# A change to a kernel

A Trainium2 kernel in raw Bass. Each change is traced through the code before it is run; then its result is given, and at the end why.

## The kernel

This version passes the check below. Parts that the changes do not touch are left out, as marked.

~~~python
from contextlib import ExitStack
import concourse.bass as bass
from concourse import mybir
ALU = mybir.AluOpType
ACT = mybir.ActivationFunctionType
F32 = mybir.dt.float32
BF16 = mybir.dt.bfloat16
F16 = mybir.dt.float16
I32 = mybir.dt.int32
U32 = mybir.dt.uint32
AX_X = mybir.AxisListType.X
P = 128
TILES = 32
D = 256
KC = D // P
# ... lines 16 to 18 left out
G = 4
GT = G * P
GROUPS = TILES // G
LN_EPS = 1e-5
class Tally:
    def __init__(self, sem, turn, per):
        self.sem, self.base, self.per, self.n = sem, turn * per, per, 0
# ... lines 26 to 28 left out
    def wait(self, eng):
        eng.wait_ge(self.sem, self.base + self.n)
    def close(self):
# ... lines 32 to 44 stand in the diff
    def wait(self, eng):
        eng.wait_ge(self.loaded, 16 * len(self.sources))
    def free(self):
        self.stack.close()
class Ring:
    def __init__(self, name, sem, banks, uses):
        assert len(uses) % len(banks) == 0
        self.banks, self.uses = banks, uses
        self.n_banks, self.per = len(banks), len(uses)
        self.full = sem(name + "_full")
        self.taken = [sem(f"{name}_taken{b}") for b in range(len(banks))]
        self.at = {u: n for n, u in enumerate(uses)}
    def bank(self, use):
        return self.banks[self.at[use] % self.n_banks]
    def start_empty(self, eng):
        for s in self.taken:
            eng.sem_inc(s, 1)
    def skip(self, eng, use):
        eng.sem_inc(self.full, 1)
        eng.sem_inc(self.taken[self.at[use] % self.n_banks], 1)
# ... lines 65 to 67 left out
    def wait_full(self, eng, turn, use):
        eng.wait_ge(self.full, turn * self.per + self.at[use] + 1)
# ... lines 70 to 73 left out
    def wait_taken(self, eng, turn, use):
        n = self.at[use]
        eng.wait_ge(self.taken[n % self.n_banks], turn * (self.per // self.n_banks) + n // self.n_banks + 2)
# ... lines 77 to 84 left out
def finish_rows(dve, keep, link, t, bst):
    link.wait(dve)
    link.inc(dve.bn_stats(bst[:, :], keep["X"][:, t, :]))
    link.wait(dve)
    link.inc(dve.bn_aggr(keep["MV"][:, t, :], bst[:, :]))
def groups(eng, group):
    for g in range(GROUPS):
# ... lines 92 to 98 stand in the diff
        def sem(name):
            return keep["semaphore"](f"{tag}_{name}")
        def bank(name):
            return ctx.enter_context(nc.psum_tensor(f"{tag}_ps_{name}", [P, 512], F32))
        X, MV, ident, marks = keep["X"], keep["MV"], keep["ident"], keep["marks"]
        wq, wk, wv, wo, bq, bk, bv, bo = (w.at[n] for n in ("wq", "wk", "wv", "wo", "bq", "bk", "bv", "bo"))
        rstd = sb("rstd", [P, TILES])
        nmr = sb("nmr", [P, TILES])
        bq4 = sb("bq4", [P, 2, KC])
        ones_h = sb("ones_h", [P, P], BF16)
# ... lines 109 to 117 stand in the diff
        xn = sb("xn", [P, G, D])
        xnT = sb("xnT", [P, KC, GT])
        kraw = sb("kraw", [P, 2, GT])
        qT = sb("qT", [P, 2, 2, KC, GT])
        kT = sb("kT", [P, 2, KC, GT])
# ... lines 123 to 126 left out
        rden = sb("rden", [P, D])
        oT = sb("oT", [P, 2, KC, P])
# ... lines 129 to 134 stand in the diff
        ps_m = bank("m")
        s_banks = [ps_s[:, r, :, :].rearrange("p c n -> p (c n)") for r in range(4)]
        ctx_loaded = [sem(f"ctx_loaded{s}") for s in range(2)]
        rstd_sq, rstd_ready, norm_ready = sem("rstd_sq"), sem("rstd_ready"), sem("norm_ready")
        bias_ready, bvw_ready, zero_ready = sem("bias_ready"), sem("bvw_ready"), sem("zero_ready")
        bo_full, bo_taken = sem("bo_full"), sem("bo_taken")
# ... lines 141 to 145 left out
        s_full, max_ready, p_ready = sem("s_full"), sem("max_ready"), sem("p_ready")
        t_full, t_taken = sem("t_full"), sem("t_taken")
# ... lines 148 to 153 stand in the diff
        def _(sp):
            def load(g):
                s = g % 2
# ... lines 157 to 166 stand in the diff
                sp.wait_ge(k_ready, KC * (g - 2) + KC)
                sp.wait_ge(delta_ready, g - 1)
                load(g)
        @block.scalar
        def _(act):
            def keys(g, c, src):
                n = g * KC + c
                act.wait_ge(k_full, n + 1)
# ... lines 175 to 181 stand in the diff
                                         scale=rstd[:, t:t + 1], bias=nmr[:, t:t + 1])
                ins.then_inc(xn_ready, 1)
# ... lines 184 to 187 left out
            def queries(g, s, c, src):
                act.wait_ge(q_full, g * KC + c + 1)
                for e in range(2):
                    ins = act.activation(qT[:, s, e, c, :], src, ACT.Identity, scale=marks[:, e:e + 1],
                                         bias=bq4[:, e, c:c + 1])
                ins.then_inc(q_taken, 1)
            def values(g, s, n, src):
                act.wait_ge(v_full, g * 2 + n + 1)
                pairs = v[:, s, n * HEADS:(n + 1) * HEADS, :].rearrange("p a (b e) -> p a b e", b=3)
                act.activation(pairs[:, :, 0:3:2, :], src.rearrange("p (a b e) -> p a b e", b=2, e=DK),
                               ACT.Copy).then_inc(v_taken, 1)
# ... lines 199 to 202 left out
            def outputs(t, parity):
# ... lines 204 to 206 left out
                act.activation(y[:, parity, :], ps_m[:, 0:D], ACT.Copy).then_inc(y_taken, 1)
            def group(g, s):
                more = not is_last(g)
                m = ps_m[:, :]
                for u in range(G):
# ... lines 212 to 230 left out
                        queries(g + 1, 1 - s, u - 1, m)
                    if more and u == 3:
# ... lines 233 to 257 stand in the diff
        @block.gpsimd
        def _(pool):
            def split(g, s):
# ... lines 261 to 267 stand in the diff
                    link.inc(pool.tensor_tensor(piece[:, 2 + n, :], piece[:, n, :],
                                                marks[:, 2 + n:3 + n].broadcast_to([P, GT]), ALU.mult))
                    pool.wait_ge(link.sem, link.base + link.n)
                    ins = pool.tensor_tensor(rest[:, :] if n == 0 else delta3[:, s, :], part, piece[:, 2 + n, :], ALU.add)
# ... lines 272 to 276 left out
            def keys(g, s, c):
                pool.wait_ge(k_taken, g * KC + c + 1)
                pool.tensor_tensor(kT[:, s, c, :], kraw[:, c % 2, :], tau[:, s, :], ALU.mult).then_inc(k_ready, 1)
            def rows(t, parity):
# ... lines 281 to 283 left out
                pool.tensor_tensor(tmp[:, parity:parity + 1, :], x,
                                   bo2[:, :].rearrange("p (a n) -> p a n", a=1), ALU.add).then_inc(tmp_ready, 1)
                pool.wait_ge(tmp_ready, t + 1)
                pool.wait_ge(y_taken, t + 1)
                pool.tensor_tensor(x, y[:, parity, :].rearrange("p (a n) -> p a n", a=1),
                                   tmp[:, parity:parity + 1, :], ALU.add).then_inc(x_ready, 1)
            def group(g, s):
                more = not is_last(g)
                for u in range(G):
# ... lines 293 to 295 left out
                    if not at_start(t, 2):
                        rows(t - 2, u % 2)
                    if more and u == 0:
# ... lines 299 to 304 stand in the diff
            pool.wait_ge(bo_taken, 1)
            groups(pool, group)
            for t in (TILES - 2, TILES - 1):
                rows(t, t % 2)
        @block.tensor
# ... lines 310 to 316 stand in the diff
                ins.then_inc(k_full, 1)
            def columns(g, n, dst):
                pe.wait_ge(xn_ready, g + 1)
                for u in (2 * n, 2 * n + 1):
                    for k in range(KC):
                        at = k * 256 + (u % 2) * P
                        ins = pe.transpose(dst[:, at:at + P], xn[:, u, k * P:(k + 1) * P], ident[:, :])
# ... lines 324 to 330 left out
            def values(s, n, dst):
                for u in range(2):
                    at = (2 * n + u) * P
                    for k in range(KC):
                        ins = pe.matmul(dst[:, u * D:(u + 1) * D], ctx_t[:, s, k, at:at + P], wv[:, k, :],
                                        start=(k == 0), stop=(k == KC - 1))
                ins.then_inc(v_full, 1)
# ... lines 338 to 418 left out
            def group(g, s):
                more = not is_last(g)
                m = ps_m[:, :]
                for u in range(G):
# ... lines 423 to 430 left out
                    if not at_start(t, 2):
# ... lines 432 to 437 left out
                        if integers and t == TOTALS_AT + 1:
                            pe.wait_ge(integers.mean_link, 1)
# ... lines 440 to 450 left out
                    if integers and t == TOTALS_AT:
                        after_second_filler(g, u)
                        integers.totals(pe, ps_m[:, D:D + 3])
# ... lines 454 to 456 left out
            pe.wait_ge(bvw_ready, 2)
# ... lines 458 to 472 stand in the diff
                output_rows(t, t % 2)
        @block.vector
        def _(dve):
# ... lines 476 to 488 left out
            def divide(t, parity):
                dve.wait_ge(o_full, t + 1)
                dve.reciprocal(rden[:, :], ps_o[:, D:2 * D]).then_inc(den_ready, 1)
# ... lines 492 to 501 left out
            def group(g, s):
                for u in range(G):
# ... lines 504 to 508 left out
                    if integers and t == TOTALS_AT:
# ... lines 510 to 534 stand in the diff
            for t in (TILES - 2, TILES - 1):
# ... lines 536 to 540 left out
class BitWeights:
    names = ("gate", "up", "down")
    def __init__(self, nc, keep, w):
        self.stack = ExitStack()
        self.w = w
        self.raw = [w.at[n] for n in self.names]
        def sb(name, shape, dt=F32):
            return self.stack.enter_context(nc.sbuf_tensor(f"bq_{name}", shape, dt, side="right"))
# ... lines 549 to 555 left out
        self.consts, self.sums_ready, self.summed = (
            keep["semaphore"]("bq_consts"), keep["semaphore"]("bq_sums_ready"), keep["semaphore"]("bq_summed"))
        self.mean_link, self.scales_ready = keep["semaphore"]("bq_mean_link"), keep["semaphore"]("bq_scales_ready")
        self.shifted, self.whole, self.clipped = (
            keep["semaphore"]("bq_shifted"), keep["semaphore"]("bq_whole"), keep["semaphore"]("bq_clipped"))
# ... lines 561 to 577 left out
    def scales(self, dve, src):
# ... lines 579 to 583 left out
        dve.reciprocal(self.wscale[:, :], self.wmean[:, 0:3]).then_inc(self.scales_ready, 1)
    def rounded(self, act, i):
        n, q = i // 8, i % 4
        at = slice(q * 512, (q + 1) * 512)
        r = self.raw[n][:, at]
        if i % 8 < 4:
            act.wait_ge(self.scales_ready, 1)
            act.activation(r, r, ACT.Identity, scale=self.wscale[:, n:n + 1], bias=self.shift[:, 0:1]).then_inc(
# ... lines 592 to 600 left out
    def free(self):
        self.stack.close()
TOKENS = TILES * P
EXPERTS = 8
CAPACITY = TOKENS // EXPERTS
SLOTS = CAPACITY // P
# ... lines 607 to 616 left out
def shared_ffn(nc, keep, w, probs, idx, row_dram, sum_dram, load_held, following):
    tag = "sh"
    ROUNDS = 15
    ET = EXPERTS * TILES
    PIECE = TILES // 2
    PIECES = 2 * EXPERTS
    with ExitStack() as ctx:
        def sb(name, shape, dt=F32):
            return ctx.enter_context(nc.sbuf_tensor(f"{tag}_{name}", shape, dt))
        def sem(name):
            return keep["semaphore"](f"{tag}_{name}")
        X, MV, ident = keep["X"], keep["MV"], keep["ident"]
        w1, w2, gate, b1, b2 = (w.at[n] for n in ("w1", "w2", "gate", "b1", "b2"))
        rstd = sb("rstd", [P, TILES])
# ... lines 631 to 639 left out
        before = sb("before", [P, P])
# ... lines 641 to 644 left out
        part = sb("part", [P, 1])
# ... lines 646 to 667 left out
        hi = sb("hi", [P, ET])
        lo = sb("lo", [P, ET], BF16)
# ... lines 670 to 674 left out
        banks = [ctx.enter_context(nc.psum_tensor(f"{tag}_ps{b}", [P, 512], F32)) for b in range(8)]
# ... lines 676 to 682 left out
        rstd_sq, rstd_done = sem("rstd_sq"), sem("rstd_done")
# ... lines 684 to 692 left out
        sum_v = sum_dram.rearrange("(t p) n -> p t n", p=P)
        block = ctx.enter_context(nc.Block())
# ... lines 695 to 718 left out
        def _(pool):
            pool.memset(ones[:, :], 1.0).then_inc(pool_link, 1)
            pool.memset(carry[:, :], 1.0).then_inc(pool_link, 1)
            pool.wait_ge(pool_link, 2)
            pool.affine_select(out=before[:, :], in_=ones[:, :], compare_op=ALU.is_gt, fill=0.0, base=0,
                               pattern=[[1, P]], channel_multiplier=-1).then_inc(consts, 1)
            pool.memset(carry[:, :].rearrange("p (e t) -> p e t", e=EXPERTS)[:, :, 0:1], 0.0).then_inc(consts, 1)
            pool.iota(iota_i[:, :], [[1, P]], base=0, channel_multiplier=0).then_inc(pool_link, 1)
            pool.iota(part_i[:, :], [[0, 1]], base=0, channel_multiplier=1).then_inc(pool_link, 1)
            pool.iota(tile_i[:, :], [[0, EXPERTS], [1, TILES]], base=0, channel_multiplier=0).then_inc(pool_link, 1)
            pool.wait_ge(pool_link, 5)
            pool.tensor_copy(iota[:, :], iota_i[:, :]).then_inc(consts, 1)
            pool.tensor_copy(iota_b[:, :], iota_i[:, :]).then_inc(consts, 1)
            pool.tensor_copy(part[:, :], part_i[:, :]).then_inc(consts, 1)
            pool.tensor_copy(tile_f[:, :], tile_i[:, :]).then_inc(consts, 1)
# ... lines 734 to 837 left out
            def norm(g):
                if g >= 2:
                    dve.wait_ge(row_stored[g % 2], g // 2 * 16)
                    first.wait_full(dve, g - 2, "xt1")
                for u in range(G):
                    t = g * G + u
                    dve.tensor_scalar(row[:, g % 2, u, :], X[:, t, :], MV[:, t, 0:1], rstd[:, t:t + 1], ALU.subtract,
                                      ALU.mult).then_inc(xn_ready, 1)
# ... lines 846 to 995 left out
def load_expert(sp, w, held, s, e):
    one = slice(e, e + 1)
    for name, src in (("w1", w["W1"].rearrange("e (k p) n -> p e k n", p=P)[:, one, :, :]),
                      ("w2", w["W2"].rearrange("e (k p) n -> p e k n", p=P)[:, one, :, :]),
# ... lines 1000 to 1006 stand in the diff
            return ctx.enter_context(nc.sbuf_tensor(f"{tag}_{name}", shape, dt))
        def sem(name):
            return keep["semaphore"](f"{tag}_{name}")
        X, MV, ident = keep["X"], keep["MV"], keep["ident"]
        w1, w2, b1, b2, w_loaded = held["w1"], held["w2"], held["b1"], held["b2"], held["loaded"]
        row = sb("row", [P, 2, SLOTS, ROW])
        score = sb("score", [P, 2, SLOTS])
# ... lines 1014 to 1045 stand in the diff
                pool.tensor_copy(tok[:, s:s + 1, :], idx[:, slice(e, e + 1), :]).then_inc(tok_ready, 1)
                pool.wait_ge(tok_ready, e + 1)
                for c in range(SLOTS):
                    pool.indirect_dma_start(out=row[:, s, c, :], out_offset=None, in_=row_dram[:, :],
                                            in_offset=bass.IndirectOffsetOnAxis(ap=tok[:, s, c:c + 1], axis=0),
                                            ).then_inc(gathered[s], 16)
            gather(0, 0)
            def turn(i, last):
                for s in range(2):
                    e = i * 2 + s
                    if not (last and s == 1):
                        gather(1 - s, e + 1)
                    pool.wait_ge(y_ready, e + 2)
                    for c in range(SLOTS):
# ... lines 1060 to 1067 stand in the diff
        def _(act):
            def columns(e):
# ... lines 1070 to 1074 left out
            def turn(i, last):
                for s in range(2):
                    e = i * 2 + s
                    act.wait_ge(w_loaded[s], i * 64 + 64)
                    for c in range(HCH):
                        main.wait_full(act, e, f"up{c}")
                        main.take(act.activation(hT[:, c, :], main.bank(f"up{c}")[:, :], ACT.Gelu_apprx_tanh,
                                                 bias=b1[:, s, c:c + 1]), f"up{c}")
# ... lines 1083 to 1127 left out
        def _(dve):
            dve.sem_inc(scores_out, 1)
            dve.sem_inc(y_ready, 1)
            dve.sem_inc(y_stored, 2)
            for i in range(0, EXPERTS // 2):
                for s in range(2):
                    e = i * 2 + s
                    dve.wait_ge(gathered[s], (i + 1) * 16 * SLOTS)
# ... lines 1136 to 1139 left out
                    dve.wait_ge(y_stored, e + 1)
                    for u in range(SLOTS):
                        main.wait_full(dve, e, f"y{u}")
                        main.take(dve.tensor_tensor(tmp[:, u, :], main.bank(f"y{u}")[:, 0:D], b2[:, s, :], ALU.add),
                                  f"y{u}")
                    dve.wait_ge(scores_out, e + 2)
                    for u in range(SLOTS):
# ... lines 1147 to 1160 stand in the diff
        def sb(name, shape, dt=F32):
            return ctx.enter_context(nc.sbuf_tensor(f"{tag}_{name}", shape, dt))
        def sem(name):
            return keep["semaphore"](f"{tag}_{name}")
        X, MV, ident = keep["X"], keep["MV"], keep["ident"]
        wmean = integers.wmean
# ... lines 1167 to 1170 left out
        rstd = sb("rstd", [P, TILES])
        nmr = sb("nmr", [P, TILES])
# ... lines 1173 to 1181 left out
        bst = sb("bst", [P, 6])
        banks = [ctx.enter_context(nc.psum_tensor(f"{tag}_ps{b}", [P, 512], F32)) for b in range(8)]
# ... lines 1184 to 1187 left out
        rstd_sq, setup = sem("rstd_sq"), sem("setup")
# ... lines 1189 to 1191 left out
        block = ctx.enter_context(nc.Block())
        @block.sync
        def _(sp):
            following.load(sp)
        @block.scalar
        def _(act):
            def norm(t):
                act.activation(xn[:, t % 2, :], X[:, t, :], ACT.Identity, scale=rstd[:, t:t + 1],
                               bias=nmr[:, t:t + 1]).then_inc(xn_ready, 1)
# ... lines 1201 to 1210 left out
            def h_rounded(t):
                act.wait_ge(asc_ready, t + 1)
                act.activation(hr[:, :], h[:, t % 2, :], ACT.Identity, scale=asc[:, t % 2, 1:2],
                               bias=shift[:, 0:1]).then_inc(hr_ready, 1)
# ... lines 1215 to 1365 left out
def windowed_attention(nc, keep, w, ctxT, following):
    tag = "wa"
    with ExitStack() as ctx:
        def sb(name, shape, dt=F32):
            return ctx.enter_context(nc.sbuf_tensor(f"{tag}_{name}", shape, dt))
        def sem(name):
            return keep["semaphore"](f"{tag}_{name}")
        X, MV, ident = keep["X"], keep["MV"], keep["ident"]
        waT, wc, pt, len_i = (w.at[n] for n in ("waT", "wc", "pt", "len"))
        first_key = sb("first_key", [P, TILES])
        last = sb("last", [P, TILES])
# ... lines 1377 to 1379 left out
        rstd = sb("rstd", [P, TILES])
        ctx_t = sb("ctx_t", [P, 2, KC, GT])
# ... lines 1382 to 1394 left out
        bst = sb("bst", [P, 6])
        banks = [ctx.enter_context(nc.psum_tensor(f"{tag}_ps{b}", [P, 512], F32)) for b in range(8)]
# ... lines 1397 to 1400 left out
        ctx_loaded = [sem(f"ctx_loaded{s}") for s in range(2)]
        pool_link, consts, rstd_sq, setup = sem("pool_link"), sem("consts"), sem("rstd_sq"), sem("setup")
# ... lines 1403 to 1406 left out
        block = ctx.enter_context(nc.Block())
        @block.sync
        def _(sp):
            for g in range(2):
                sp.dma_start(ctx_t[:, g, :, :], ctxT_v[:, :, g * GT:(g + 1) * GT]).then_inc(ctx_loaded[g], 16)
            following.load(sp)
            for g in range(2, GROUPS):
                cp.wait_full(sp, g - 2, "v1")
                sp.dma_start(ctx_t[:, g % 2, :, :], ctxT_v[:, :, g * GT:(g + 1) * GT]).then_inc(ctx_loaded[g % 2], 16)
        @block.gpsimd
        def _(pool):
            pool.iota(iota_i[:, :], [[1, P]], base=0, channel_multiplier=0).then_inc(pool_link, 1)
            pool.wait_ge(pool_link, 1)
            pool.tensor_copy(iota[:, :], iota_i[:, :]).then_inc(consts, 1)
# ... lines 1421 to 1561 left out
            def norm(g):
                if g >= 1:
                    xt.wait_full(dve, g - 1, "xt1")
                for u in range(G):
                    t = g * G + u
                    dve.tensor_scalar(xn[:, u:u + 1, :], X[:, t:t + 1, :], MV[:, t, 0:1],
                                      rstd[:, t:t + 1], ALU.subtract, ALU.mult).then_inc(xn_ready, 1)
# ... lines 1569 to 1646 left out
ECH = PK_EXPERTS // P
PICKS = PK_HEADS * PK_TOP
TB = 16
TP = TB // 2
# ... lines 1651 to 1653 left out
PAIRS = TILES // 2
UNITS = ECH // 2
def product_key_experts(nc, keep, w, experts_w, x_dram):
    tag = "pk"
    with ExitStack() as ctx:
        def sb(name, shape, dt=F32):
            return ctx.enter_context(nc.sbuf_tensor(f"{tag}_{name}", shape, dt))
        def sem(name):
            return keep["semaphore"](f"{tag}_{name}")
        X, MV, ident = keep["X"], keep["MV"], keep["ident"]
# ... lines 1664 to 1667 left out
        rstd = sb("rstd", [P, TILES])
# ... lines 1669 to 1693 left out
        rows = sb("rows", [P, 4, PICKS], F16)
# ... lines 1695 to 1703 left out
        bst = sb("bst", [P, 6])
# ... lines 1705 to 1717 left out
        rstd_sq, setup, xn_ready, stats = sem("rstd_sq"), sem("setup"), sem("xn_ready"), sem("stats")
# ... lines 1719 to 1732 left out
        block = ctx.enter_context(nc.Block())
        @block.sync
        def _(sp):
            for g in range(GROUPS):
                at = slice(g * G * D, (g + 1) * G * D)
                sp.dma_start(x_dram[:, at], X[:, g * G:(g + 1) * G, :].rearrange("p a n -> p (a n)")).then_inc(
                    x_stored[g], 16)
                if g == 1:
                    for dst, src in ((wq, w["wq"]), (keys, w["keys"]), (gamma[:, :], w["gamma"]),
                                     (beta[:, :], w["beta"])):
                        sp.dma_start(dst, src).then_inc(w_loaded, 16)
            for t in range(TILES):
                if t % G == 0:
                    sp.wait_ge(x_stored[t // G], 16)
                if t >= 2:
                    tail.wait_taken(sp, t - 2, "y")
                sp.dma_start(xo[:, t % 2, :], x_dram[:, t * D:(t + 1) * D]).then_inc(xo_loaded[t % 2], 16)
# ... lines 1750 to 1776 left out
            def norm(t):
                for k in range(KC):
                    ins = act.activation(xb[:, t % 2, k, :], XT[:, t // 2, k, t % 2 * P:(t % 2 + 1) * P], ACT.Identity,
                                         scale=bn[:, k, 0:1], bias=bn[:, k, 1:2])
                ins.then_inc(xb_ready, 1)
# ... lines 1782 to 1920 left out
            def norm(g):
                for u in range(G):
                    t = g * G + u
                    if g:
                        xt.wait_full(dve, g - 1, f"xt{u // 2}")
                    dve.tensor_scalar(xn[:, u, :], X[:, t, :], MV[:, t, 0:1], rstd[:, t:t + 1], ALU.subtract,
                                      ALU.mult).then_inc(xn_ready, 1)
# ... lines 1928 to 2080 left out
MOE = 8
def top2_experts(nc, keep, w, out):
    tag = "mo"
    with ExitStack() as ctx:
        def sb(name, shape, dt=F32):
            return ctx.enter_context(nc.sbuf_tensor(f"{tag}_{name}", shape, dt))
        def sem(name):
            return keep["semaphore"](f"{tag}_{name}")
        X, MV, ident = keep["X"], keep["MV"], keep["ident"]
# ... lines 2090 to 2092 left out
        rstd = sb("rstd", [P, TILES])
# ... lines 2094 to 2105 left out
        banks = [ctx.enter_context(nc.psum_tensor(f"{tag}_ps{b}", [P, 512], F32)) for b in range(8)]
# ... lines 2107 to 2110 left out
        rstd_sq = sem("rstd_sq")
# ... lines 2112 to 2120 left out
        block = ctx.enter_context(nc.Block())
        @block.sync
        def _(sp):
            for g in range(0, GROUPS):
                sp.wait_ge(acc_ready, g + 1)
                sp.dma_start(out_v[:, bass.ds(g * G, G), :], acc[:, 1, :, :]).then_inc(stored, 16)
            sp.wait_ge(stored, 16 * (GROUPS + 1))
        @block.gpsimd
        def _(pool):
            pool.iota(iota_i[:, :], [[1, MOE]], base=0, channel_multiplier=0).then_inc(pool_link, 1)
            pool.wait_ge(pool_link, 1)
            pool.tensor_copy(iota[:, :], iota_i[:, :]).then_inc(consts, 1)
# ... lines 2133 to 2191 left out
        def _(dve):
# ... lines 2193 to 2195 left out
            def norm(g):
                if not (isinstance(g, int) and g == 0):
                    first.wait_full(dve, g - 1, "xt1")
                for u in range(G):
                    t = g * G + u
                    dve.tensor_scalar(xn[:, u:u + 1, :], X[:, t:t + 1, :], MV[:, t, 0:1],
                                      rstd[:, t:t + 1], ALU.subtract, ALU.mult).then_inc(xn_ready, 1)
            def weights(g, s):
# ... lines 2204 to 2229 left out
                shape = [P, G, MOE]
# ... lines 2231 to 2241 left out
            def turn(g, s, more):
# ... lines 2243 to 2264 left out
                dve.sem_inc(acc_ready, 1)
# ... lines 2266 to 2269 left out
def build(nc, a, out):
    with ExitStack() as ctx:
        def sb(name, shape, dt=F32):
            return ctx.enter_context(nc.sbuf_tensor(name, shape, dt))
        keep = {"X": sb("X", [P, TILES, D]), "MV": sb("MV", [P, TILES, 2]), "ident": sb("ident", [P, P]),
                "eps": sb("eps", [P, 1]), "marks": sb("marks", [P, 4]), "tau": a["tau"], "delta": a["delta"]}
        X, MV, ident = keep["X"], keep["MV"], keep["ident"]
        in_use = []
        def semaphore(name):
            in_use.append(nc.alloc_semaphore(name))
            return in_use[-1]
        def clear_semaphores():
            nc.clear_and_free_semaphores(in_use)
            nc.all_engine_barrier()
            in_use.clear()
        keep["semaphore"] = semaphore
        def chunked(v):
            return v.rearrange("(k p) n -> p k n", p=P)
        def attention_weights(n):
            w = {k: a[f"L{n}_{k}"] for k in ("wq", "wk", "wv", "wo", "bq", "bk", "bv", "bo")}
            return Ahead(nc, f"a{n}", "left", [
# ... lines 2291 to 2313 stand in the diff
                pool.memset(keep["eps"][:, :], LN_EPS)
# ... lines 2315 to 2339 stand in the diff
            expert_w = {k: a[f"L0_{k}"] for k in ("W1", "W2", "b1", "b2")}
            held = {n: c2.enter_context(nc.sbuf_tensor(f"ro_{n}", shape, F32)) for n, shape in (
                ("w1", [P, 2, KC, HID]), ("w2", [P, 2, HCH, D]), ("b1", [P, 2, HCH]), ("b2", [P, 2, D]))}
            held["loaded"] = [semaphore(f"ro_w_loaded{s}") for s in range(2)]
            def load_held(sp, s):
# ... lines 2345 to 2357 stand in the diff
            ("pt", [P, TILES], F32, a["L2_pt"]), ("len", [P, TILES], I32, a["L2_len"])])
# ... lines 2359 to 2364 stand in the diff
        windowed_attention(nc, keep, win_w, a["ctxT"], experts_w)
        win_w.free()
        clear_semaphores()
# ... lines 2368 to 2370 left out
            "beta": a["L2_beta"]}, experts_w, x_dram)
        experts_w.free()
# ... lines 2373 to 2379 stand in the diff
    import numpy as np
    def rows(v):
# ... lines 2382 to 2384 left out
    a = {"x": np.asarray(i["x"]), "ctxT": turned(np.asarray(i["ctx_1024"]).reshape(TILES * P, D))}
# ... lines 2386 to 2433 left out
~~~

## The check

Each version is built for the chip and then run in the instruction-level simulator with its race detector on. The run must end, and the outputs must be finite and agree with the reference within bounds. A version can fail by a data race, a semaphore race, a deadlock, NaN or inf, wrong values, a read of memory that it has not written, or a refusal by the build. The simulator fills memory that was never written with NaN and refuses most reads of bytes that still belong to an earlier tile.

## Change 1, to the kernel above

~~~diff
--- before.py
+++ after.py
@@ -32,13 +32,18 @@
         assert self.n == self.per, (self.sem, self.n, self.per)
 class Ahead:
     def __init__(self, nc, tag, side, parts):
-        self.stack = ExitStack()
+        self.stack, self.nc, self.tag, self.side = ExitStack(), nc, tag, side
         self.loaded = nc.alloc_semaphore(f"{tag}_w_loaded")
         self.at, self.sources = {}, []
         for name, shape, dt, source in parts:
-            t = self.stack.enter_context(nc.sbuf_tensor(f"{tag}_{name}", shape, dt, side=side))
-            self.at[name] = t
-            self.sources.append((t[tuple(slice(None) for _ in shape)], source))
+            t = self.room(name, shape, dt)
+            self.add(t[tuple(slice(None) for _ in shape)], source)
+    def room(self, name, shape, dt=F32):
+        self.at[name] = self.stack.enter_context(
+            self.nc.sbuf_tensor(f"{self.tag}_{name}", shape, dt, side=self.side))
+        return self.at[name]
+    def add(self, dst, source):
+        self.sources.append((dst, source))
     def load(self, sp):
         for dst, src in self.sources:
             sp.dma_start(dst, src).then_inc(self.loaded, 16)
@@ -92,7 +97,14 @@
         group(g, g % 2)
 def is_last(g):
     return isinstance(g, int) and g == GROUPS - 1
-def attention(nc, keep, tag, w, ctxT, following, load_first=False, integers=None):
+class Arrival:
+    PARTS = ((0, G), (G, 4 * G), (4 * G, TILES))
+    LATE = 2 * G
+    def __init__(self, sems, load=None, x_first=False):
+        self.sems, self.load, self.x_first = sems, load, x_first
+    def wait(self, eng, t):
+        eng.wait_ge(self.sems[t // (TILES // 4)], 16)
+def attention(nc, keep, tag, w, inputs, ctxT, following, load_first=False, integers=None, arrival=None):
     with ExitStack() as ctx:
         def sb(name, shape, dt=F32):
             return ctx.enter_context(nc.sbuf_tensor(f"{tag}_{name}", shape, dt))
@@ -109,9 +121,7 @@
         bvw = sb("bvw", [P, KC, P])
         bo2 = sb("bo2", [P, D])
         ones = sb("ones", [P, 3 * DK])
-        ctx_t = sb("ctx_t", [P, 2, KC, GT])
-        tau = sb("tau", [P, 2, GT])
-        delta = sb("delta", [P, 2, GT])
+        ctx_t, tau, delta = (inputs.at[n] for n in ("ctx_t", "tau", "delta"))
         piece = sb("piece", [P, 4, GT], BF16)
         rest = sb("rest", [P, GT])
         delta3 = sb("delta3", [P, 2, GT], BF16)
@@ -129,6 +139,7 @@
         y = sb("y", [P, 2, D])
         tmp = sb("tmp", [P, 2, D])
         bst = sb("bst", [P, 6])
+        first_bst = sb("first_bst", [P, TILES, 6])
         ps_s = ctx.enter_context(nc.psum_tensor(f"{tag}_ps_s", [P, 4, 4, P], F32))
         ps_t = [bank(f"t{n}") for n in range(2)]
         ps_o = bank("o")
@@ -148,6 +159,15 @@
         o_full, den_ready, o_taken = sem("o_full"), sem("den_ready"), sem("o_taken")
         y_full, y_taken, tmp_ready, x_ready = sem("y_full"), sem("y_taken"), sem("tmp_ready"), sem("x_ready")
         row_link = sem("row_link")
+        stats_link, stats_ready = sem("stats_link"), sem("stats_ready")
+        parts = Arrival.PARTS if arrival else ((0, TILES),)
+        def part_of(g):
+            return [lo <= g * G < hi for lo, hi in parts].index(True)
+        def wait_context(eng, g, s):
+            if g == 0:
+                inputs.wait(eng)
+            else:
+                eng.wait_ge(ctx_loaded[s], (g - s) * 24 + 48 * s)
         ctx_v = ctxT.rearrange("(k p) n -> p k n", p=P)
         block = ctx.enter_context(nc.Block())
         @block.sync
@@ -157,10 +177,12 @@
                 sp.dma_start(ctx_t[:, s, :, :], ctx_v[:, :, g * GT:(g + 1) * GT]).then_inc(ctx_loaded[s], 16)
                 sp.dma_start(tau[:, s, :], keep["tau"][:, g * GT:(g + 1) * GT]).then_inc(ctx_loaded[s], 16)
                 sp.dma_start(delta[:, s, :], keep["delta"][:, g * GT:(g + 1) * GT]).then_inc(ctx_loaded[s], 16)
-            load(0)
             if load_first:
+                inputs.load(sp)
                 w.load(sp)
             load(1)
+            if arrival and arrival.load:
+                arrival.load(sp)
             following.load(sp)
             for g in range(2, GROUPS):
                 sp.wait_ge(v_full, 2 * (g - 2) + 2)
@@ -175,7 +197,13 @@
                 if not at_start(n, 2):
                     act.wait_ge(k_ready, n - 1)
                 act.activation(kraw[:, c % 2, :], src, ACT.Identity, bias=bk[:, c:c + 1]).then_inc(k_taken, 1)
+            def deviations(n):
+                lo, hi = parts[n]
+                if arrival:
+                    act.wait_ge(stats_ready, n + 1)
+                act.activation(rstd[:, lo:hi], MV[:, lo:hi, 1], ACT.Sqrt, bias=keep["eps"][:, 0:1]).then_inc(rstd_sq, 1)
             def norm(g):
+                act.wait_ge(norm_ready, part_of(g) + 1)
                 for u in range(G):
                     t = g * G + u
                     ins = act.activation(xn[:, u:u + 1, :], X[:, t:t + 1, :], ACT.Identity,
@@ -233,25 +261,28 @@
                         values(g + 1, 1 - s, 1, m)
                         if g + 2 < GROUPS:
                             norm(g + 2)
+                    if arrival and t == Arrival.LATE:
+                        deviations(2)
                     if integers and g == 3 and u < 3:
                         integers.magnitudes(act, u)
                     if integers and 0 <= t - ROUND_FROM < 12:
                         integers.rounded(act, 2 * (t - ROUND_FROM))
                         integers.rounded(act, 2 * (t - ROUND_FROM) + 1)
-            act.activation(rstd[:, :], MV[:, :, 1], ACT.Sqrt, bias=keep["eps"][:, 0:1]).then_inc(rstd_sq, 1)
+            deviations(0)
+            norm(0)
             w.wait(act)
             for c in range(KC):
                 keys(0, c, s_banks[c])
-            act.wait_ge(norm_ready, 1)
-            norm(0)
-            values(0, 0, 0, ps_o[:, :])
-            values(0, 0, 1, ps_m[:, :])
             for n in range(2):
                 columns(0, n, ps_t[n][:, :])
             act.wait_ge(bias_ready, 1)
             for c in range(KC):
                 queries(0, 0, c, s_banks[2 + c])
+            if arrival:
+                deviations(1)
             norm(1)
+            values(0, 0, 0, ps_o[:, :])
+            values(0, 0, 1, ps_m[:, :])
             groups(act, group)
             for t in (TILES - 2, TILES - 1):
                 outputs(t, t % 2)
@@ -261,7 +292,7 @@
                 link = Tally(delta_link, g, 5)
                 if not at_start(g, 1):
                     pool.wait_ge(delta_ready, g)
-                pool.wait_ge(ctx_loaded[s], (g - s) * 24 + 48)
+                wait_context(pool, g, s)
                 for n, part in enumerate((delta[:, s, :], rest[:, :])):
                     link.inc(pool.tensor_copy(piece[:, n, :], part))
                     pool.wait_ge(link.sem, link.base + link.n)
@@ -299,6 +330,7 @@
                         split(g + 1, 1 - s)
             if integers:
                 integers.constants(pool)
+            w.wait(pool)
             split(0, 0)
             for c in range(KC):
                 keys(0, 0, c)
@@ -310,7 +342,7 @@
         def _(pe):
             def keys(g, s, c, dst):
                 if c == 0:
-                    pe.wait_ge(ctx_loaded[s], (g - s) * 24 + 48)
+                    wait_context(pe, g, s)
                 for k in range(KC):
                     ins = pe.matmul(dst, wk[:, k, c * P:(c + 1) * P], ctx_t[:, s, k, :], start=(k == 0),
                                     stop=(k == KC - 1))
@@ -458,15 +490,15 @@
             for k in range(KC):
                 ins = pe.matmul(ps_m[:, 0:D], bvw[:, k, :], wo[:, k, :], start=(k == 0), stop=(k == KC - 1))
             ins.then_inc(bo_full, 1)
-            values(0, 0, ps_o[:, :])
-            pe.wait_ge(bo_taken, 1)
-            values(0, 1, ps_m[:, :])
             for n in range(2):
                 columns(0, n, ps_t[n][:, :])
             for c in range(KC):
                 queries(0, c, s_banks[2 + c])
             pe.wait_ge(zero_ready, 4)
             scores(0, 0, 0)
+            values(0, 0, ps_o[:, :])
+            pe.wait_ge(bo_taken, 1)
+            values(0, 1, ps_m[:, :])
             groups(pe, group)
             for t in (TILES - 2, TILES - 1):
                 pe.wait_ge(y_taken, t)
@@ -510,25 +542,64 @@
                         integers.scales(dve, ps_m[:, D:D + 3])
                     if not at_start(t, 2):
                         row_stats(t - 2)
+                    if arrival and t < Arrival.LATE:
+                        lo = 4 * G + 2 * t
+                        arrived_stats(lo, lo + 2)
+                        if t == Arrival.LATE - 1:
+                            dve.sem_inc(stats_ready, 1)
+                    if arrival and t == Arrival.LATE + 1:
+                        scales_of(2)
                     if integers and t >= ROUND_FROM + 5 and (t - ROUND_FROM - 5) % 4 == 0:
                         integers.limited(dve, (t - ROUND_FROM - 5) // 4)
+            stats_done = [0]
+            def arrived_stats(lo, hi):
+                for t in range(lo, hi):
+                    if t == lo or t % (TILES // 4) == 0:
+                        arrival.wait(dve, t)
+                    ins = dve.bn_stats(first_bst[:, t, :], X[:, t, :])
+                ins.then_inc(stats_link, 1)
+                stats_done[0] += 1
+                dve.wait_ge(stats_link, stats_done[0])
+                for t in range(lo, hi):
+                    ins = dve.bn_aggr(MV[:, t, :], first_bst[:, t, :])
+                ins.then_inc(stats_link, 1)
+                stats_done[0] += 1
+                dve.wait_ge(stats_link, stats_done[0])
+            def scales_of(n):
+                lo, hi = parts[n]
+                dve.wait_ge(rstd_sq, n + 1)
+                dve.reciprocal(rstd[:, lo:hi], rstd[:, lo:hi]).then_inc(rstd_ready, 1)
+                dve.wait_ge(rstd_ready, n + 1)
+                dve.scalar_tensor_tensor(nmr[:, lo:hi], MV[:, lo:hi, 0], -1.0, rstd[:, lo:hi], ALU.mult,
+                                         ALU.mult).then_inc(norm_ready, 1)
+            def first_rows():
+                arrived_stats(*parts[0])
+                dve.sem_inc(stats_ready, 1)
+                scales_of(0)
             dve.memset(v[:, :, :, DK:2 * DK], 0.0).then_inc(zero_ready, 1)
             ones_v = ones[:, :].rearrange("p (a b) -> p a b", a=3)
             dve.memset(ones_v[:, 1, :], 0.0).then_inc(zero_ready, 1)
             dve.memset(ones_v[:, 0:3:2, :], 1.0).then_inc(zero_ready, 1)
             dve.memset(ones_h[:, :], 1.0 / DK ** 0.5).then_inc(zero_ready, 1)
+            if arrival and arrival.x_first:
+                first_rows()
             w.wait(dve)
             for k in range(KC):
                 dve.tensor_scalar(bvw[:, k, :], ident[:, :], 0.0, bv[:, k:k + 1], ALU.mult, ALU.add).then_inc(bvw_ready, 1)
             for e in range(2):
                 ins = dve.tensor_scalar(bq4[:, e, :], bq[:, :], marks[:, e:e + 1], None, ALU.mult)
             ins.then_inc(bias_ready, 1)
-            dve.wait_ge(rstd_sq, 1)
-            dve.reciprocal(rstd[:, :], rstd[:, :]).then_inc(rstd_ready, 1)
-            dve.wait_ge(rstd_ready, 1)
-            dve.scalar_tensor_tensor(nmr[:, :], MV[:, :, 0], -1.0, rstd[:, :], ALU.mult, ALU.mult).then_inc(norm_ready, 1)
+            if not arrival:
+                scales_of(0)
+            elif not arrival.x_first:
+                first_rows()
+            if arrival:
+                arrived_stats(*parts[1])
+                dve.sem_inc(stats_ready, 1)
             dve.wait_ge(bo_full, 1)
             dve.tensor_tensor(bo2[:, :], ps_m[:, 0:D], bo[:, :], ALU.add).then_inc(bo_taken, 1)
+            if arrival:
+                scales_of(1)
             softmax(0, 0)
             groups(dve, group)
             divide(TILES - 1, (TILES - 1) % 2)
@@ -1000,7 +1071,7 @@
                       ("b1", w["b1"][:, one, :]), ("b2", w["b2"][:, one, :])):
         dst = held[name][:, s:s + 1, :, :] if name[0] == "w" else held[name][:, s:s + 1, :]
         sp.dma_start(dst, src).then_inc(held["loaded"][s], 16)
-def routed_ffn(nc, keep, w, held, idx, row_dram, sum_dram):
+def routed_ffn(nc, keep, w, held, idx, row_dram, sum_dram, y, tok, scattered, following):
     tag = "ro"
     with ExitStack() as ctx:
         def sb(name, shape, dt=F32):
@@ -1014,32 +1085,22 @@
         xnT = sb("xnT", [P, KC, CAPACITY])
         hT = sb("hT", [P, HCH, CAPACITY])
         tmp = sb("tmp", [P, SLOTS, D])
-        y = sb("y", [P, 2, SLOTS, D])
-        tok = sb("tok", [P, 2, SLOTS], U32)
-        bst = sb("bst", [P, TILES, 6])
         banks = [ctx.enter_context(nc.psum_tensor(f"{tag}_ps{b}", [P, 512], F32)) for b in range(6)]
         first = Ring(f"{tag}_first", sem, banks[0:2], ["xt0", "xt1"])
         main = Ring(f"{tag}_main", sem, banks[2:6], [f"up{c}" for c in range(HCH)] + [f"y{u}" for u in range(SLOTS)])
         gathered = [sem(f"gathered{s}") for s in range(2)]
-        scattered = sem("scattered")
         tok_ready = sem("tok_ready")
         scores_out = sem("scores_out")
         y_stored = sem("y_stored")
         y_ready = sem("y_ready")
-        x_loaded = [sem(f"x_loaded{q}") for q in range(4)]
-        bn_link = sem("bn_link")
-        sum_v = sum_dram.rearrange("(t p) n -> p t n", p=P)
         block = ctx.enter_context(nc.Block())
         @block.sync
         def _(sp):
+            following.load(sp)
             for i in range(1, EXPERTS // 2):
                 for s in range(2):
                     sp.wait_ge(y_ready, (i - 1) * 2 + s + 2)
                     load_expert(sp, w, held, s, i * 2 + s)
-            sp.wait_ge(scattered, 16 * SLOTS * EXPERTS)
-            for q in range(4):
-                part = slice(q * TILES // 4, (q + 1) * TILES // 4)
-                sp.dma_start(X[:, part, :], sum_v[:, part, :]).then_inc(x_loaded[q], 16)
         @block.gpsimd
         def _(pool):
             def gather(s, e):
@@ -1060,8 +1121,9 @@
                         pool.indirect_dma_start(out=sum_dram[:, :], in_=y[:, s, c, :], in_offset=None,
                                                 out_offset=bass.IndirectOffsetOnAxis(ap=tok[:, s, c:c + 1], axis=0),
                                                 compute_op=ALU.add).then_inc(scattered, 16)
-                    pool.wait_ge(scattered, (e + 1) * 16 * SLOTS)
-                    pool.sem_inc(y_stored, 1)
+                    if not (last and s == 1):
+                        pool.wait_ge(scattered, (e + 1) * 16 * SLOTS)
+                        pool.sem_inc(y_stored, 1)
             for i in range(0, EXPERTS // 2):
                 turn(i, i == EXPERTS // 2 - 1)
         @block.scalar
@@ -1147,14 +1209,6 @@
                         main.wait_taken(dve, e, f"y{u}")
                         ins = dve.tensor_scalar(y[:, s, u, :], tmp[:, u, :], score[:, s, u:u + 1], None, ALU.mult)
                     ins.then_inc(y_ready, 1)
-            for t in range(TILES):
-                if t % (TILES // 4) == 0:
-                    dve.wait_ge(x_loaded[t // (TILES // 4)], 16)
-                ins = dve.bn_stats(bst[:, t, :], X[:, t, :])
-            ins.then_inc(bn_link, 1)
-            dve.wait_ge(bn_link, 1)
-            for t in range(TILES):
-                dve.bn_aggr(MV[:, t, :], bst[:, t, :])
 def bit_ffn(nc, keep, integers, following):
     tag = "bf"
     with ExitStack() as ctx:
@@ -2291,23 +2345,30 @@
                 ("wq", [P, KC, D], F32, chunked(w["wq"])), ("wk", [P, KC, D], F32, chunked(w["wk"])),
                 ("wv", [P, KC, D], F32, chunked(w["wv"])), ("bq", [P, KC], F32, w["bq"]), ("bk", [P, KC], F32, w["bk"]),
                 ("bv", [P, KC], F32, w["bv"]), ("wo", [P, KC, D], F32, chunked(w["wo"])), ("bo", [P, D], F32, w["bo"])])
+        def attention_inputs(n, side):
+            ahead = Ahead(nc, f"i{n}", side, [])
+            ahead.add(ahead.room("ctx_t", [P, 2, KC, GT])[:, 0, :, :], chunked(a["ctxT"])[:, :, 0:GT])
+            for m in ("tau", "delta"):
+                ahead.add(ahead.room(m, [P, 2, GT])[:, 0, :], a[m][:, 0:GT])
+            return ahead
         att_w = attention_weights(0)
+        att_in = attention_inputs(0, "left")
+        att_w.add(keep["marks"][:, :], a["marks"])
+        x_loaded = [semaphore(f"x_loaded{q}") for q in range(4)]
+        def load_rows(sp, q, rows, sems):
+            part = slice(q * TILES // 4, (q + 1) * TILES // 4)
+            sp.dma_start(X[:, part, :], rows[:, part, :]).then_inc(sems[q], 16)
         with ExitStack() as c2:
-            x_loaded = [c2.enter_context(nc.semaphore(f"x_loaded{q}")) for q in range(4)]
-            c_loaded = c2.enter_context(nc.semaphore("c_loaded"))
             id_zero = c2.enter_context(nc.semaphore("id_zero"))
-            start_link = c2.enter_context(nc.semaphore("start_link"))
-            bst = c2.enter_context(nc.sbuf_tensor("bst0", [P, TILES, 6], F32))
             block = c2.enter_context(nc.Block())
             @block.sync
             def _(sp):
-                for q in range(4):
-                    part = slice(q * TILES // 4, (q + 1) * TILES // 4)
-                    sp.dma_start(X[:, part, :], a["x"].rearrange("t p d -> p t d")[:, part, :]).then_inc(
-                        x_loaded[q], 16)
-                sp.dma_start(keep["marks"][:, :], a["marks"]).then_inc(c_loaded, 16)
+                rows = a["x"].rearrange("t p d -> p t d")
+                load_rows(sp, 0, rows, x_loaded)
                 att_w.load(sp)
-                sp.wait_ge(c_loaded, 16)
+                att_in.load(sp)
+                for q in range(1, 4):
+                    load_rows(sp, q, rows, x_loaded)
             @block.gpsimd
             def _(pool):
                 pool.memset(ident[:, :], 0.0).then_inc(id_zero, 1)
@@ -2315,25 +2376,19 @@
                 pool.wait_ge(id_zero, 1)
                 pool.affine_select(out=ident[:, :], in_=ident[:, :], compare_op=ALU.not_equal, fill=1.0,
                                    base=0, pattern=[[-1, P]], channel_multiplier=1)
-            @block.vector
-            def _(dve):
-                for t in range(TILES):
-                    if t % (TILES // 4) == 0:
-                        dve.wait_ge(x_loaded[t // (TILES // 4)], 16)
-                    ins = dve.bn_stats(bst[:, t, :], X[:, t, :])
-                ins.then_inc(start_link, 1)
-                dve.wait_ge(start_link, 1)
-                for t in range(TILES):
-                    dve.bn_aggr(MV[:, t, :], bst[:, t, :])
         ffn_w = Ahead(nc, "sh", "right", [
             ("gate", [P, KC, EXPERTS], F32, chunked(a["L0_gate"])), ("w1", [P, KC, HID], F32, chunked(a["L0_Ws1"])),
             ("b1", [P, HCH], F32, a["L0_bs1"]), ("w2", [P, HCH, D], F32, chunked(a["L0_Ws2"])),
             ("b2", [P, D], F32, a["L0_bs2"])])
-        attention(nc, keep, "a0", att_w, a["ctxT"], ffn_w)
+        attention(nc, keep, "a0", att_w, att_in, a["ctxT"], ffn_w, arrival=Arrival(x_loaded, x_first=True))
+        att_in.free()
         att_w.free()
+        clear_semaphores()
         row_dram = nc.dram_tensor("row_dram", (TOKENS, ROW), F32, kind="Internal").ap()
         sum_dram = nc.dram_tensor("sum_dram", (TOKENS, D), F32, kind="Internal").ap()
         att_w = attention_weights(1)
+        scattered = semaphore("ro_scattered")
+        sums_loaded = [semaphore(f"sums_loaded{q}") for q in range(4)]
         with ExitStack() as c2:
             idx = c2.enter_context(nc.sbuf_tensor("idx", [P, EXPERTS, SLOTS], U32))
             probs = c2.enter_context(nc.sbuf_tensor("gate_probs", [P, TILES, EXPERTS], F32))
@@ -2345,13 +2400,20 @@
                 load_expert(sp, expert_w, held, s, s)
             shared_ffn(nc, keep, ffn_w, probs, idx, row_dram, sum_dram, load_held, att_w)
             ffn_w.free()
-            routed_ffn(nc, keep, expert_w, held, idx, row_dram, sum_dram)
-        clear_semaphores()
+            att_in = attention_inputs(1, "right")
+            y = att_in.room("last_y", [P, 2, SLOTS, D])
+            tok = att_in.room("last_tok", [P, 2, SLOTS], U32)
+            routed_ffn(nc, keep, expert_w, held, idx, row_dram, sum_dram, y, tok, scattered, att_in)
+        def load_sums(sp):
+            sp.wait_ge(scattered, 16 * SLOTS * EXPERTS)
+            for q in range(4):
+                load_rows(sp, q, sum_dram.rearrange("(t p) n -> p t n", p=P), sums_loaded)
         bit_w = Ahead(nc, "bw", "right", [
             (n, [P, KC * INNER], F32, a[f"L1_w_{n}"].rearrange("(k p) n -> p k n", p=P))
             for n in BitWeights.names])
         integers = BitWeights(nc, keep, bit_w)
-        attention(nc, keep, "a1", att_w, a["ctxT"], bit_w, integers=integers)
+        attention(nc, keep, "a1", att_w, att_in, a["ctxT"], bit_w, integers=integers,
+                  arrival=Arrival(sums_loaded, load=load_sums))
         att_w.free()
         win_w = Ahead(nc, "ww", "left", [
             ("waT", [P, KC, D], F32, chunked(a["L2_W_aT"])), ("wc", [P, 2 * KC, D], F32, chunked(a["L2_W_c"])),
@@ -2359,6 +2421,7 @@
         bit_ffn(nc, keep, integers, win_w)
         integers.free()
         bit_w.free()
+        att_in.free()
         experts_w = Ahead(nc, "ew", "right", [
             ("downT", [P, KC, PK_EXPERTS], F32, chunked(a["L2_downT"][:, 0:PK_EXPERTS])),
             ("up", [P, ECH, D], F32, a["L2_up"][0:PK_EXPERTS, :].rearrange("(c p) n -> p c n", p=P))])
@@ -2373,7 +2436,9 @@
         att_w = attention_weights(3)
         moe_w = Ahead(nc, "mw", "right", [("gate", [P, KC, MOE], F32, chunked(a["L3_gate"])),
                                  ("we", [P, KC, MOE, D], F32, a["L3_we"])])
-        attention(nc, keep, "a3", att_w, a["ctxT"], moe_w, load_first=True)
+        att_in = attention_inputs(3, "left")
+        attention(nc, keep, "a3", att_w, att_in, a["ctxT"], moe_w, load_first=True)
+        att_in.free()
         att_w.free()
         top2_experts(nc, keep, moe_w, out)
 def lay_out(i):
~~~

### Trace

1. The hunks in order.
- `Ahead`: split into `room` and `add`; `wait` still counts `16 * len(self.sources)`.
- `Arrival`: tile parts (0,4), (4,16), (16,32); `LATE` = 8; four semaphores, one per eight tiles.
- `attention`: `ctx_t`, `tau`, `delta` come from `inputs`; new `first_bst` (768 bytes), `stats_link`, `stats_ready`, `wait_context`.
- Sync: `load(0)` goes, `inputs.load` under `load_first`, `arrival.load` before `following.load`.
- Scalar: `deviations(n)`, a `norm_ready` wait in `norm`, and `values` moved last in the prologue.
- Pool and PE: `w.wait(pool)`, `wait_context`, and PE values after `scores(0, 0, 0)`.
- Vector: `arrived_stats`, `scales_of`, `first_rows`.
- `routed_ffn`: `y`, `tok`, `scattered` are passed in; the reload of `X` and its statistics go, and the last scatter wait is skipped.
- `build`: the first block loses its statistics; `clear_semaphores()` moves from after `routed_ffn` to after a0; input sets go left, right, left.

2. `Ahead` counts. `att_w` of a0 has eight sources plus `marks`, so `wait` asks for 144. The `add` precedes `att_w.load(sp)`, so nine DMAs raise it by 144. Who reads `marks` early? Pool in `split` (after the new `w.wait(pool)`), Scalar in `queries` (after `w.wait(act)`), Vector in `bq4` (after `w.wait(dve)`). Each is covered. `inputs` has three sources, hence 48; `last_y` and `last_tok` use `room` only and add none.

3. Context counts. `load(g)` adds 48 to `ctx_loaded[s]`. Slot 0 now gets its first content from `inputs`. g=1: (0)*24+48 = 48, one load. g=2: 48, one load on semaphore 0. g=3: 48+48 = 96, two loads. g=6: 144, loads 2, 4, 6. g=7: 192, loads 1, 3, 5, 7. All are full totals. Could load 2 overwrite slot 0 early? It waits for `v_full` 2, `k_ready` 2 and `delta_ready` 1, which still name the last readers of slot 0, despite values moving later on PE.

4. Prologue, a0. Vector waits `x_loaded[0]`, runs `bn_stats` on tiles 0..3, waits `stats_link` 1, runs `bn_aggr`, waits 2, and raises `stats_ready` to 1. Scalar `deviations(0)` waits 1 and raises `rstd_sq` to 1. `scales_of(0)` waits 1, takes the reciprocal, waits `rstd_ready` 1, writes `nmr` and raises `norm_ready` to 1. `norm(0)` waits that. The Trainium skill's VectorE page warns that a same-engine read after write is not safe without a semaphore; every such pair here has its wait.

5. Is there a cycle in the rest of the prologue? PE: keys, the `bo` matmuls, columns (needs `xn_ready` 1), queries, scores, values, with `bo_taken` before values(1). Vector: `bvw`, `bq4`, tiles 4..15, `stats_ready` 2, then `bo_full`, `bo_taken`, then `scales_of(1)` waiting `rstd_sq` 2. Scalar: keys, columns, `bias_ready`, queries, `deviations(1)` on `stats_ready` 2, `norm(1)` on `norm_ready` 2, values. PE reaches columns and queries without `bo_taken`; Vector needs only `bo_full`, issued before columns. The printed waits form no cycle. In a1 `first_rows` comes after `bq4`; Scalar only stands longer at `deviations(0)`.

6. Is `xn` overwritten by `norm(1)` too soon? Scalar has evacuated both transposed column banks for group 0 first, so PE has finished reading `xn`. `ps_m` is shared by `bo` and `values(0, 1, ps_m)`; `bo_taken` separates them.

7. The first in-loop use of `ps_m` on PE must follow Scalar's values read, which now comes after queries and `norm(1)`. A `q_taken` wait would no longer imply it. The PE waits of group 0 are in left-out lines. In every later group the last prior-group filler of `m` is also `values(g+1, 1)`, so a general guard has to name that read; the printed lines show no missing one.

8. Late part. Vector t=0 handles tiles 16,17 after `sems[2]`; t=4 handles 24,25 after `sems[3]`; t=7 handles 30,31 and raises `stats_ready` to 3. Scalar at t=8 runs `deviations(2)`; Vector at t=9 runs `scales_of(2)`. The first `norm` needing part 2 is `norm(4)`, called with g=2, u=3, so t=11. `part_of(1..3)` is 1 and `part_of(4..7)` is 2. `row_stats(t-2)` has touched `MV` up to tile 6 by t=8, disjoint from 16..31. Without `arrival`, part (0,32) gives waits of 1 everywhere, right for a3.

9. Pool's `rows` reads `X` into `tmp` before its `y_taken` wait. Who orders tile 0 after the DMA? Pool waits `bo_taken` 1, and Vector issues that after its waits on `sems[0]` and `sems[1]`, so tiles 0..15 are covered. For tile 16 Pool has already waited `y_taken` 16 in `rows(15)`; Scalar issued that after `norm(4)` at t=11, which waited `norm_ready` 3, which follows `sems[2]` and `sems[3]`. This closes too.

10. Routed end. Initial `y_stored` is 2; experts 0..6 add 7; expert 7 on Vector needs 8. Skipping the last increment starves no one. `y_ready` reaches 9 and Pool waits 9 for e=7. The last four scatters read `last_y` and `last_tok`, held until `att_in.free()` after `bit_ffn`. In a1 sync waits `16 * SLOTS * EXPERTS` = 512, the total of all 32 scatters, before reading `sum_dram`. The DMA page's warning that only full counts prove landing is met. Scatters of experts e and e+1 remain separated by the retained wait.

11. Stack order. a0: `att_w`, `att_in` left, freed in reverse. Right: `ffn_w` freed, then `att_in`, `bit_w`, `integers`; freed `integers`, `bit_w`, `att_in`. a3: left, reversed. Routed gains 16 KiB of inputs; a1 gains 8224+768 bytes; `bit_ffn` keeps about 24 KiB more. Totals need left-out shapes and cannot be formed.

12. Semaphores. The clear after a0 comes when every `ctx_loaded` and `x_loaded` DMA count has been waited for; the `Ahead` semaphores are not in `in_use`. sh, ro, a1, bq, bf and wa now hold semaphores together against the 256 on the core, of which some are reserved; left-out names prevent a count, but the printed lists are far from it.

13. Weighing. No fault follows from the printed lines. The riskiest new access is the last scatter reading `last_y` and updating `sum_dram`, which `sp.wait_ge(scattered, 16 * SLOTS * EXPERTS)` and the late `att_in.free()` follow. Residual doubts are the unseen guard of `ps_m`, SBUF space and the semaphore total. The forecast is a pass.

Verdict before the run: it passes the check (chance of passing: 81 in 100).

### Result

The version passed the check. It also gave the right result on a Trainium2 chip.

## Why change 1 passed

A near version failed with a data race:

~~~text
RaceCondition: Single-core race (core 0)
READ(marks) without proper synchronization with prior op WRITE(marks) that updates i0_w_loaded to 64, but this READ only waited on i0_w_loaded >= 0. The prior op is SDMA packets on HWDGE queue of SP (qSPDynamicHW) engines 0,1,2,3,4,5,6,7,8,9,10,11,12,13,14,15 (#12 on engine 0).
Prior Instruction I-64 :  SP DMACopy out=[dt.float32@marks_set:[[4, 128], [1, 4]]] in=[dt.float32@in_marks_set:[[4, 128], [1, 4]]] queue=qSPDynamicHW mode=Copy oob_is_err=True cce_op=AluOpType.bypass single_packet=False ant_dge_precooked=True  update:S[i0_w_loaded]+=16
[cut]
~~~

From that version to this one:

~~~diff
--- before.py
+++ after.py
@@ -331,4 +331,5 @@
             if integers:
                 integers.constants(pool)
+            w.wait(pool)
             split(0, 0)
             for c in range(KC):
@@ -2353,5 +2354,5 @@
         att_w = attention_weights(0)
         att_in = attention_inputs(0, "left")
-        att_in.add(keep["marks"][:, :], a["marks"])
+        att_w.add(keep["marks"][:, :], a["marks"])
         x_loaded = [semaphore(f"x_loaded{q}") for q in range(4)]
         def load_rows(sp, q, rows, sems):
~~~

The easiest break is `marks`. The passing kernel waited for it in its first block with `sp.wait_ge(c_loaded, 16)`; this change deletes that wait. `marks` now rides in `att_w`, so `Ahead.wait` asks for 9 × 16 = 144 in a0. Vector has `w.wait(dve)` before `bq4`, Scalar has `w.wait(act)` before `queries`, and Pool, which multiplies by `marks[:, 2 + n:3 + n]` in `split`, has the added `w.wait(pool)`.

The near version used `att_in.add(keep["marks"][:, :], a["marks"])`. That gives `inputs` four sources, which is the message's `i0_w_loaded to 64`. Only Pool and PE reach `inputs.wait` through `wait_context`. The reader with `i0_w_loaded >= 0` is likely Vector's `bq4` instruction: `w.wait(dve)` covers another semaphore. Scalar's `queries` follows `q_full`, which PE raises after its own `inputs.wait`.

Moving the source to `att_w` repairs Vector; 48 on `i0_w_loaded` no longer includes `marks`, and `w.wait(pool)` waits on the semaphore that does. That version without the Pool wait was not run.

The rule comes from the code and the message: each reader has to be covered before its first read, most simply by a wait, directly or through another engine, on the semaphore that the writing DMA raises. The DMA page adds that only the full count proves the data landed.

The trace in hindsight. The forecast was right. Step 2 decided it: nine sources, 144, and a wait before each of the three readers of `marks`. The counts recomputed in steps 3, 4, 8, 9, 10 and 11 hold, among them 192 for g=7, t=11 for `norm(4)`, 512 for the scatters and 8224 bytes. Step 7 rested on left-out PE lines, step 11 on left-out shapes, and step 12's "far from it" on unseen names. The pass settles that the `ps_m` guard, the space and the semaphore total suffice; the chip run gave the right result as well. The final step named the last scatter as the riskiest access, while the near version failed at `marks`.

To carry over. When a load moves from one completion semaphore's group to another, list every engine that reads the buffer and check that each is covered before its first read, most simply by a wait, directly or through another engine, on the new group's full count.
